# A change to a kernel

A Trainium2 kernel in raw Bass. Each change is traced through the code before it is run; then its result is given, and at the end why.

## The inputs

From the reference program:

~~~python
kernel_name = 'mk_adj_preln_d1_adj_r2_10f0ae'
_drawn_inputs = setup_inputs
def setup_inputs(seed: int=0):
    np.random.seed(seed)
    _w = jnp.asarray
    def _rec_inputs():
        import jax
        import jax.numpy as jnp
        _gk = jax.random.key(seed)
        x = -0.0001538 + 1 * jax.random.normal(jax.random.fold_in(_gk, 1), (128, 128, 384), jnp.float32)
        _w = (1.0 + jnp.arange(128, dtype=jnp.float32)) ** (-0.5)
        _w = _w / _w.mean()
        _pij = jnp.clip(0.125 * _w[:, None] * _w[None, :], 0.0, 1.0)
        _a = jax.random.uniform(jax.random.fold_in(_gk, 2), (128, 128, 128)) < _pij
        _a = jnp.logical_or(_a, jnp.swapaxes(_a, -1, -2))
        _a = jnp.logical_or(_a, jnp.eye(128, dtype=bool))
        _af = _a.astype(jnp.float32)
        _af = _af * jax.random.uniform(jax.random.fold_in(_gk, 3), (128, 128, 128), jnp.float32, 0.05, 4.42607)
        adj = _af
        return (x, adj)
    x, adj = _rec_inputs()
    def _L0_gnn_setup():
        import jax, jax.numpy as jnp
        import numpy as np
        NUM_HEADS = 12
        HIDDEN = 384
        HEAD = HIDDEN // NUM_HEADS
        SCALE = HIDDEN ** (-0.5)
        key = jax.random.key(seed)
        ks = jax.random.split(key, 8)
        B, N = (16, 256)
        std = HIDDEN ** (-0.5)
        return {'x': jax.random.normal(ks[0], (B, N, HIDDEN), dtype=jnp.float32), 'encoding_bias': jax.random.normal(ks[1], (B, N, N), dtype=jnp.float32), 'Wq': jax.random.normal(ks[2], (HIDDEN, HIDDEN), dtype=jnp.float32) * std, 'Wk': jax.random.normal(ks[3], (HIDDEN, HIDDEN), dtype=jnp.float32) * std, 'Wv': jax.random.normal(ks[4], (HIDDEN, HIDDEN), dtype=jnp.float32) * std, 'bv': jax.random.normal(ks[5], (HIDDEN,), dtype=jnp.float32) * 0.01, 'Wo': jax.random.normal(ks[6], (HIDDEN, HIDDEN), dtype=jnp.float32) * std, 'bo': jax.random.normal(ks[7], (HIDDEN,), dtype=jnp.float32) * 0.01}
    _L0_gnn_all = _L0_gnn_setup()
    _L0_gnn_in = {k: v for k, v in _L0_gnn_all.items() if k in ('Wq', 'Wk', 'Wv', 'bv', 'Wo', 'bo')}
    del _L0_gnn_all
    return {'x': x, 'adj': adj, 'L0_gnn_Wq': _L0_gnn_in['Wq'], 'L0_gnn_Wk': _L0_gnn_in['Wk'], 'L0_gnn_Wv': _L0_gnn_in['Wv'], 'L0_gnn_bv': _L0_gnn_in['bv'], 'L0_gnn_Wo': _L0_gnn_in['Wo'], 'L0_gnn_bo': _L0_gnn_in['bo']}
def setup_inputs(seed=0):
    import zlib
    import numpy as np
    out = dict(_drawn_inputs(seed))
    spreads = {}
    factors = {'L0_gnn_Wq': 3.928, 'L0_gnn_Wk': 3.898, 'L0_gnn_bv': 5.599, 'L0_gnn_bo': 6.18}
    for name, (base, spread) in spreads.items():
        noise = np.random.default_rng([zlib.crc32(name.encode()), seed]).standard_normal(out[name].shape)
        drawn = base * np.exp(spread * noise) if base else spread * noise
        out[name] = jnp.asarray(drawn.astype(out[name].dtype))
    for name, factor in factors.items():
        out[name] = (out[name] * factor).astype(out[name].dtype)
    return out
~~~

## The kernel

This version passes the check below.

~~~python
from contextlib import ExitStack
import concourse.bass as bass
from concourse import mybir
F32 = mybir.dt.float32
F32R = mybir.dt.float32r
ALU = mybir.AluOpType
ACT = mybir.ActivationFunctionType
AX_X = mybir.AxisListType.X
HEADS = 12
PAIR = 2
RING = 4
X_RING = 12
V_RING = 8
ASIDE_RING = 3
EPS = 1e-5
DMA = 16
SQUARE = 32
BANKS = 4
USES = ["av", "h_t", "qk0", "o", "qk1", "qk2", "v"]
AHEAD = {"av": -4, "h_t": 4, "o": -4, "v": 2}
EXP_ORDER = [t * 4 + j for half in (0, 2) for t in range(3) for j in (half, half + 1)]
def turn(step, name):
    return step * len(USES) + USES.index(name)
def first_of(step):
    return step - step % PAIR
def attention_layer(nc, x, adj, wq_t, wk_t, wv_t, wo_t, bv, bo, out):
    graphs, nodes, width = x.shape
    head = width // HEADS
    tiles = width // 128
    quads = 128 // head
    scale = float(width) ** -0.5
    squares = nodes // SQUARE
    qk_tiles = 2 * tiles
    halves = 2
    def there(graph):
        return 0 <= graph < graphs
    def landed(graph, ring):
        return DMA * (graph // ring + 1)
    def wait(eng, semaphore, value):
        if value > 0:
            eng.wait_ge(semaphore, value)
    with ExitStack() as ctx:
        def sb(name, shape, dtype=F32):
            return ctx.enter_context(nc.sbuf_tensor(name, [128, *shape], dtype))
        def sem(name):
            return ctx.enter_context(nc.semaphore(name))
        identity = sb("identity", [128])
        minus_half = sb("minus_half", [1])
        minus_one = sb("minus_one", [1])
        eps_column = sb("eps_column", [1])
        bv_rows = sb("bv_rows", [width])
        bo_rows = sb("bo_rows", [width])
        w_names = ["q", "k", "v", "o"]
        w_full = {n: sb(f"w_{n}", [tiles, width]) for n in w_names}
        w_hi = {n: sb(f"w_{n}_hi", [tiles, width], F32R) for n in w_names}
        w_lo = {n: sb(f"w_{n}_lo", [tiles, width], F32R) for n in w_names}
        x_in = sb("x_in", [X_RING, width])
        x_bo = sb("x_bo", [RING, width])
        adj_in = sb("adj_in", [RING, nodes])
        out_rows = sb("out_rows", [RING, width])
        bn_parts = sb("bn_parts", [RING, 6])
        mean_var = sb("mean_var", [RING, 2])
        var_eps = sb("var_eps", [RING, 1])
        minus_mean = sb("minus_mean", [RING, 1])
        rstd = sb("rstd", [RING, 1])
        h_rows = sb("h_rows", [2, width])
        h_hi = sb("h_hi", [2, tiles, PAIR, nodes], F32R)
        h_lo = sb("h_lo", [2, tiles, PAIR, nodes], F32R)
        qk_t = sb("qk_t", [2, qk_tiles, PAIR, nodes])
        v_rows = sb("v_rows", [V_RING, width])
        scores = sb("scores", [2, tiles, quads, nodes])
        minus_max = sb("minus_max", [2, tiles, quads])
        max_abs = sb("max_abs", [2, HEADS])
        probs = sb("probs", [2, HEADS, nodes])
        sums = sb("sums", [2, HEADS])
        inverse = sb("inverse", [2, HEADS])
        factor = sb("factor", [2, HEADS])
        turned = sb("turned", [2, squares, HEADS, SQUARE])
        attn_t = sb("attn_t", [2, squares, HEADS, SQUARE])
        o_hi = sb("o_hi", [2, tiles, nodes], F32R)
        o_lo = sb("o_lo", [2, tiles, nodes], F32R)
        aside = [nc.dram_tensor(f"aside{n}", [128, HEADS * nodes], F32, kind="Internal").ap()
                 for n in range(ASIDE_RING)]
        ps_scores = [ctx.enter_context(nc.psum_tensor(f"ps_scores{j}", [128, 512], F32))
                     for j in range(quads)]
        ps_turn = [ctx.enter_context(nc.psum_tensor(f"ps_turn{n}", [128, 512], F32))
                   for n in range(BANKS)]
        s_weights = {n: sem(f"s_weights_{n}") for n in w_names}
        s_bo = sem("s_bo")
        s_bv = sem("s_bv")
        s_x = [sem(f"s_x{s}") for s in range(X_RING)]
        s_adj = [sem(f"s_adj{s}") for s in range(RING)]
        s_stored = [sem(f"s_stored{s}") for s in range(RING)]
        s_aside = [sem(f"s_aside{s}") for s in range(ASIDE_RING)]
        s_moved = [sem(f"s_moved{s}") for s in range(2)]
        s_blank = sem("s_blank")
        s_constants = sem("s_constants")
        s_small = sem("s_small")
        s_h = sem("s_h")
        s_x_bo = sem("s_x_bo")
        s_attn = sem("s_attn")
        s_h_t = sem("s_h_t")
        s_qk = sem("s_qk")
        s_v = sem("s_v")
        s_scores = sem("s_scores")
        s_av = sem("s_av")
        s_o = sem("s_o")
        s_w_hi = sem("s_w_hi")
        s_h_hi = sem("s_h_hi")
        s_qk_out = sem("s_qk_out")
        s_exp = sem("s_exp")
        s_v_raw = sem("s_v_raw")
        s_o_hi = sem("s_o_hi")
        s_w_lo = sem("s_w_lo")
        s_parts = sem("s_parts")
        s_stats = sem("s_stats")
        s_h_lo = sem("s_h_lo")
        s_v_out = sem("s_v_out")
        s_biased = sem("s_biased")
        s_abs = sem("s_abs")
        s_inverse = sem("s_inverse")
        s_factor = sem("s_factor")
        s_turned = sem("s_turned")
        s_o_lo = sem("s_o_lo")
        s_out = sem("s_out")
        block = ctx.enter_context(nc.Block())
        def rows(dram, graph):
            return dram[bass.ds(graph, 1), :, :].rearrange("g n d -> n (g d)")
        def in_bank(step, name):
            return ps_turn[turn(step, name) % BANKS]
        def by_tile(bank):
            return bank[:, 0:width].rearrange("p (t n) -> p t n", t=tiles)
        @block.sync
        def _(sp):
            def load_x(graph):
                wait(sp, s_x_bo, graph - X_RING + 1)
                place = graph % X_RING
                sp.dma_start(x_in[:, place, :], rows(x, graph)).then_inc(s_x[place], DMA)
            def load_adj(graph):
                wait(sp, s_biased, quads * (graph - RING + 1))
                place = graph % RING
                sp.dma_start(adj_in[:, place, :], rows(adj, graph)).then_inc(s_adj[place], DMA)
            def store(graph):
                place = graph % RING
                sp.wait_ge(s_out, graph + 1)
                sp.dma_start(rows(out, graph), out_rows[:, place, :]).then_inc(s_stored[place], DMA)
            def put_aside(graph):
                place = graph % ASIDE_RING
                sp.wait_ge(s_turned, graph + 1)
                if there(graph - ASIDE_RING):
                    sp.wait_ge(s_moved[(graph - ASIDE_RING) % 2], landed(graph - ASIDE_RING, 2))
                places = aside[place].rearrange("(j a) (i f) -> i a j f", j=squares, i=squares)
                for i in range(squares):
                    sp.dma_start(places[i], turned[i * SQUARE:(i + 1) * SQUARE, graph % 2, :, :, :].rearrange(
                        "a j h n -> a j (h n)")).then_inc(s_aside[place], DMA)
            def step(s):
                if there(s + 3):
                    load_adj(s + 3)
                if there(s - 4):
                    store(s - 4)
                if there(s + 10):
                    load_x(s + 10)
                if there(s - 1):
                    put_aside(s - 1)
            def load_weights(n, w):
                sp.dma_start(w_full[n][:], w.rearrange("(t p) n -> p t n", p=128)).then_inc(s_weights[n], DMA)
            load_x(0)
            load_x(1)
            load_x(2)
            load_weights("q", wq_t)
            load_weights("k", wk_t)
            load_x(3)
            load_weights("v", wv_t)
            sp.dma_start(bv_rows[:], bv.partition_broadcast(128)).then_inc(s_bv, DMA)
            load_x(4)
            load_adj(0)
            load_x(5)
            load_adj(1)
            sp.dma_start(bo_rows[:], bo.partition_broadcast(128)).then_inc(s_bo, DMA)
            load_weights("o", wo_t)
            load_adj(2)
            for graph in range(6, 10):
                load_x(graph)
            for s in range(graphs + 4):
                step(s)
            for place in range(RING):
                sp.wait_ge(s_stored[place], DMA * (graphs // RING))
        @block.gpsimd
        def _(pool):
            def scale_of_h(graph):
                place = graph % RING
                pool.wait_ge(s_stats, graph + 1)
                nc.gpsimd.tensor_tensor(var_eps[:, place, :], mean_var[:, place, 1:2], eps_column[:],
                                        ALU.add).then_inc(s_small, 1)
                nc.gpsimd.tensor_tensor(minus_mean[:, place, :], mean_var[:, place, 0:1], minus_one[:],
                                        ALU.mult).then_inc(s_small, 1)
            def root_of_h(graph):
                place = graph % RING
                pool.wait_ge(s_small, 3 * graph + 2)
                nc.gpsimd.tensor_tensor(rstd[:, place, :], var_eps[:, place, :], minus_half[:],
                                        ALU.pow).then_inc(s_small, 1)
            def make_h(graph):
                pool.wait_ge(s_small, 3 * graph + 3)
                wait(pool, s_h_t, graph - 1)
                nc.gpsimd.tensor_scalar(h_rows[:, graph % 2, :], x_in[:, graph % X_RING, :],
                                        minus_mean[:, graph % RING, :], rstd[:, graph % RING, :],
                                        ALU.add, ALU.mult).then_inc(s_h, 1)
            def add_bo(graph):
                if graph == 0:
                    pool.wait_ge(s_bo, DMA)
                wait(pool, s_out, graph - RING + 1)
                nc.gpsimd.tensor_tensor(x_bo[:, graph % RING, :], x_in[:, graph % X_RING, :], bo_rows[:],
                                        ALU.add).then_inc(s_x_bo, 1)
            def normalise(graph):
                pool.wait_ge(s_factor, graph + 1)
                b = graph % 2
                for t in range(tiles):
                    of = slice(t * quads, (t + 1) * quads)
                    nc.gpsimd.tensor_tensor(
                        probs[:, b, of, :], probs[:, b, of, :],
                        factor[:, b, of].unsqueeze(2).to_broadcast([128, quads, nodes]),
                        ALU.mult).then_inc(s_attn, 1)
            def bias_v(graph):
                if graph == 0:
                    pool.wait_ge(s_bv, DMA)
                pool.wait_ge(s_v_raw, graph + 1)
                nc.gpsimd.tensor_tensor(v_rows[:, graph % V_RING, :], v_rows[:, graph % V_RING, :],
                                        bv_rows[:], ALU.add).then_inc(s_v_out, 1)
            def step(s):
                if there(s - 1):
                    normalise(s - 1)
                if there(s + 6):
                    scale_of_h(s + 6)
                if there(s + 5):
                    make_h(s + 5)
                if there(s + 6):
                    root_of_h(s + 6)
                if there(s - 2):
                    add_bo(s - 2)
                if there(s + 1):
                    bias_v(s + 1)
            nc.gpsimd.memset(identity[:], 0.0).then_inc(s_blank, 1)
            nc.gpsimd.memset(minus_half[:], -0.5).then_inc(s_constants, 1)
            nc.gpsimd.memset(minus_one[:], -1.0).then_inc(s_constants, 1)
            nc.gpsimd.memset(eps_column[:], EPS).then_inc(s_constants, 1)
            pool.wait_ge(s_blank, 1)
            nc.gpsimd.affine_select(out=identity[:], in_=identity[:], compare_op=ALU.not_equal,
                                    fill=1.0, base=0, pattern=[[-1, 128]],
                                    channel_multiplier=1).then_inc(s_constants, 1)
            pool.wait_ge(s_constants, 4)
            for s in range(-6, graphs + 2):
                step(s)
        @block.tensor
        def _(pe):
            def made(step, name):
                if name in AHEAD:
                    return there(step + AHEAD[name])
                return there(first_of(step) + PAIR)
            def bank(s, name):
                before = turn(s, name) - BANKS
                while before >= turn(-4, USES[0]):
                    step, n = before // len(USES), USES[before % len(USES)]
                    if made(step, n):
                        if n == "av":
                            pe.wait_ge(s_o_lo, step + AHEAD[n] + 1)
                        elif n == "o":
                            pe.wait_ge(s_out, step + AHEAD[n] + 1)
                        elif n == "h_t":
                            pe.wait_ge(s_h_lo, step + AHEAD[n] + 1)
                        elif n == "v":
                            pe.wait_ge(s_v_raw, step + AHEAD[n] + 1)
                        else:
                            pe.wait_ge(s_qk_out, tiles * (step + PAIR) + int(n[-1]) + 1)
                        break
                    before -= BANKS
                return in_bank(s, name)
            def split_product(ps, left, right):
                parts = [(0, 0), (0, 1), (1, 0)]
                for t in range(tiles):
                    for n, (a, b) in enumerate(parts):
                        last = nc.tensor.matmul(ps, left(a, t), right(b, t), start=(t == 0 and n == 0),
                                                stop=(t == tiles - 1 and n == len(parts) - 1))
                return last
            def wait_for_weight(graph, n):
                if graph == 0:
                    pe.wait_ge(s_w_lo, w_names.index(n) + 1)
            def transpose_h(s):
                graph = s + AHEAD["h_t"]
                ps = bank(s, "h_t")
                pe.wait_ge(s_h, graph + 1)
                for t in range(tiles):
                    last = nc.tensor.transpose(ps[:, t * nodes:(t + 1) * nodes],
                                               h_rows[:, graph % 2, t * 128:(t + 1) * 128], identity[:])
                last.then_inc(s_h_t, 1)
            def project_qk(s, n):
                first = first_of(s) + PAIR
                tile = s % PAIR * tiles + n
                buffer = first // PAIR % 2
                ps = bank(s, f"qk{n}")
                pe.wait_ge(s_h_lo, first + PAIR)
                name, c = w_names[tile // tiles], tile % tiles
                wait_for_weight(first, name)
                split_product(ps[:, 0:PAIR * nodes],
                              lambda a, t: (w_hi, w_lo)[a][name][:, t, c * 128:(c + 1) * 128],
                              lambda b, t: (h_hi, h_lo)[b][:, buffer, t, :, :]).then_inc(s_qk, 1)
            def project_v(s):
                graph = s + AHEAD["v"]
                buffer = graph // PAIR % 2
                ps = bank(s, "v")
                pe.wait_ge(s_h_lo, graph + 1)
                wait_for_weight(graph, "v")
                split_product(ps[:, 0:width],
                              lambda a, t: (h_hi, h_lo)[a][:, buffer, t, graph % PAIR, :],
                              lambda b, t: (w_hi, w_lo)[b]["v"][:, t, :]).then_inc(s_v, 1)
            def make_scores(graph):
                buffer = graph // PAIR % 2
                pe.wait_ge(s_qk_out, tiles * (first_of(graph) + PAIR))
                for t in range(tiles):
                    for j in range(quads):
                        if t == 0:
                            wait(pe, s_biased, quads * (graph - 1) + j + 1)
                        of = slice(j * head, (j + 1) * head)
                        last = nc.tensor.matmul(ps_scores[j][:, t * nodes:(t + 1) * nodes],
                                                qk_t[of, buffer, t, graph % PAIR, :],
                                                qk_t[of, buffer, tiles + t, graph % PAIR, :],
                                                start=True, stop=True)
                        if t == tiles - 1:
                            last.then_inc(s_scores, 1)
            def attend(s):
                graph = s + AHEAD["av"]
                ps = bank(s, "av")
                pe.wait_ge(s_moved[graph % 2], landed(graph, 2))
                pe.wait_ge(s_v_out, graph + 1)
                for t in range(tiles):
                    for j in range(quads):
                        c = (t * quads + j) * head
                        last = nc.tensor.matmul(ps[j * head:(j + 1) * head, t * nodes:(t + 1) * nodes],
                                                v_rows[:, graph % V_RING, c:c + head],
                                                attn_t[:, graph % 2, :, t * quads + j, :],
                                                start=True, stop=True)
                last.then_inc(s_av, 1)
            def project_out(s):
                graph = s + AHEAD["o"]
                ps = bank(s, "o")
                pe.wait_ge(s_o_lo, graph + 1)
                wait_for_weight(graph, "o")
                split_product(ps[:, 0:width],
                              lambda a, t: (o_hi, o_lo)[a][:, graph % 2, t, :],
                              lambda b, t: (w_hi, w_lo)[b]["o"][:, t, :]).then_inc(s_o, 1)
            def step(s):
                pair_ahead = there(first_of(s) + PAIR)
                if there(s - 4):
                    attend(s)
                if there(s):
                    make_scores(s)
                if there(s + 4):
                    transpose_h(s)
                if pair_ahead:
                    project_qk(s, 0)
                if there(s - 4):
                    project_out(s)
                if pair_ahead:
                    project_qk(s, 1)
                    project_qk(s, 2)
                if there(s + 2):
                    project_v(s)
            pe.wait_ge(s_constants, 4)
            for s in range(-4, graphs + 4):
                step(s)
        @block.scalar
        def _(act):
            def round_weight(n):
                act.wait_ge(s_weights[n], DMA)
                nc.scalar.activation(w_hi[n][:], w_full[n][:], ACT.Copy,
                                     scale=scale if n == "q" else 1.0).then_inc(s_w_hi, 1)
            def round_h(s):
                graph = s + AHEAD["h_t"]
                first = first_of(graph)
                act.wait_ge(s_h_t, graph + 1)
                wait(act, s_qk, tiles * (first - PAIR))
                wait(act, s_v, first - PAIR)
                nc.scalar.activation(h_hi[:, graph // PAIR % 2, :, graph % PAIR, :],
                                     by_tile(in_bank(s, "h_t")), ACT.Relu).then_inc(s_h_hi, 1)
            def copy_qk(s, n):
                first = first_of(s) + PAIR
                tile = s % PAIR * tiles + n
                act.wait_ge(s_qk, tiles * first + tile + 1)
                wait(act, s_scores, quads * (first - PAIR))
                nc.scalar.activation(qk_t[:, first // PAIR % 2, tile, :, :],
                                     in_bank(s, f"qk{n}")[:, 0:PAIR * nodes].rearrange(
                                         "p (g n) -> p g n", g=PAIR),
                                     ACT.Copy).then_inc(s_qk_out, 1)
            def copy_v(s):
                graph = s - 1 + AHEAD["v"]
                act.wait_ge(s_v, graph + 1)
                wait(act, s_av, graph - V_RING + 1)
                nc.scalar.activation(v_rows[:, graph % V_RING, :], in_bank(s - 1, "v")[:, 0:width],
                                     ACT.Copy).then_inc(s_v_raw, 1)
            def exponentials(graph, places):
                b = graph % 2
                for place in places:
                    h = EXP_ORDER[place]
                    if place == 0:
                        wait(act, s_turned, graph - 1)
                    if place % (HEADS // halves) == 0:
                        act.wait_ge(s_biased, quads * graph
                                    + quads // halves * (place // (HEADS // halves) + 1))
                    last = nc.scalar.activation(probs[:, b, h, :], scores[:, b, h // quads, h % quads, :],
                                                ACT.Exp, scale=-1.0,
                                                bias=minus_max[:, b, h // quads, h % quads:h % quads + 1],
                                                accum_out=sums[:, b, h:h + 1])
                    if place == HEADS - 1:
                        last.then_inc(s_exp, 1)
            def fetch(graph):
                b = graph % 2
                place = graph % ASIDE_RING
                act.wait_ge(s_aside[place], squares * landed(graph, ASIDE_RING))
                wait(act, s_av, graph - 1)
                act.dma_start(attn_t[:, b, :, :, :].rearrange("p i h n -> p (i h n)"),
                             aside[place]).then_inc(s_moved[b], DMA)
            def round_o(s):
                graph = s + AHEAD["av"]
                act.wait_ge(s_av, graph + 1)
                wait(act, s_o, graph - 1)
                nc.scalar.activation(o_hi[:, graph % 2, :, :], by_tile(in_bank(s, "av")),
                                     ACT.Copy).then_inc(s_o_hi, 1)
            def step(s):
                pair_ahead = there(first_of(s) + PAIR)
                if there(s - 1):
                    exponentials(s - 1, (11,))
                if there(s - 3):
                    fetch(s - 3)
                if there(s - 4):
                    round_o(s)
                if there(s + 1):
                    copy_v(s)
                if there(s + 4):
                    round_h(s)
                if there(s):
                    exponentials(s, (0,))
                if pair_ahead:
                    copy_qk(s, 0)
                if there(s):
                    exponentials(s, range(1, 7))
                if pair_ahead:
                    copy_qk(s, 1)
                if there(s):
                    exponentials(s, (7, 8))
                if pair_ahead:
                    copy_qk(s, 2)
                if there(s):
                    exponentials(s, (9, 10))
            for s in range(-4, graphs + 4):
                if s < -1:
                    round_weight("qkv"[s + 4])
                step(s)
                if s == 0:
                    round_weight("o")
        @block.vector
        def _(dve):
            def rest_of_weight(n):
                dve.wait_ge(s_w_hi, w_names.index(n) + 1)
                if n == "q":
                    nc.vector.scalar_tensor_tensor(out=w_lo[n][:], in0=w_full[n][:], scalar=scale,
                                                   in1=w_hi[n][:].bitcast(F32), op0=ALU.mult,
                                                   op1=ALU.subtract).then_inc(s_w_lo, 1)
                else:
                    nc.vector.tensor_tensor(w_lo[n][:], w_full[n][:], w_hi[n][:].bitcast(F32),
                                            ALU.subtract).then_inc(s_w_lo, 1)
            def statistics(graph):
                place = graph % X_RING
                dve.wait_ge(s_x[place], landed(graph, X_RING))
                nc.vector.bn_stats(bn_parts[:, graph % RING, :], x_in[:, place, :]).then_inc(s_parts, 1)
            def mean(graph):
                place = graph % RING
                dve.wait_ge(s_parts, graph + 1)
                wait(dve, s_h, graph - RING + 1)
                nc.vector.bn_aggr(mean_var[:, place, :], bn_parts[:, place, :]).then_inc(s_stats, 1)
            def rest_of_h(s):
                graph = s + AHEAD["h_t"]
                of = (slice(None), graph // PAIR % 2, slice(None), graph % PAIR, slice(None))
                dve.wait_ge(s_h_hi, graph + 1)
                nc.vector.scalar_tensor_tensor(
                    out=h_lo[of], in0=by_tile(in_bank(s, "h_t")), scalar=0.0,
                    in1=h_hi[of].bitcast(F32), op0=ALU.max, op1=ALU.subtract).then_inc(s_h_lo, 1)
            def bias_scores(graph, j):
                place = graph % RING
                if j == 0:
                    dve.wait_ge(s_adj[place], landed(graph, RING))
                    wait(dve, s_exp, graph - 1)
                dve.wait_ge(s_scores, quads * graph + j + 1)
                for t in range(tiles):
                    last = nc.vector.tensor_tensor_reduce(
                        out=scores[:, graph % 2, t, j, :], in0=ps_scores[j][:, t * nodes:(t + 1) * nodes],
                        in1=adj_in[:, place, :], scale=-1.0, scalar=3.0e38, op0=ALU.add, op1=ALU.min,
                        accum_out=minus_max[:, graph % 2, t, j:j + 1])
                last.then_inc(s_biased, 1)
            def zero_rows(graph):
                of = scores[:, graph % 2, :, :, :].rearrange("p t j m -> p (t j) m")
                dve.wait_ge(s_biased, quads * (graph + 1))
                nc.vector.tensor_reduce(max_abs[:, graph % 2, :], of, AX_X, ALU.max,
                                        apply_absolute_value=True).then_inc(s_abs, 1)
            def turn_squares(graph):
                b = graph % 2
                dve.wait_ge(s_attn, tiles * (graph + 1))
                if there(graph - 2):
                    dve.wait_ge(s_aside[(graph - 2) % ASIDE_RING], squares * landed(graph - 2, ASIDE_RING))
                nc.vector.transpose(turned[:, b, :, :, :].rearrange("p j h n -> p h j n"),
                                    probs[:, b, :, :].rearrange("p h (j n) -> p h j n", j=squares)
                                    ).then_inc(s_turned, 1)
            def invert(graph):
                b = graph % 2
                dve.wait_ge(s_exp, graph + 1)
                nc.vector.reciprocal(inverse[:, b, :], sums[:, b, :]).then_inc(s_inverse, 1)
            def factors(graph):
                b = graph % 2
                dve.wait_ge(s_inverse, graph + 1)
                dve.wait_ge(s_abs, graph + 1)
                wait(dve, s_attn, tiles * (graph - 1))
                nc.vector.scalar_tensor_tensor(out=factor[:, b, :], in0=max_abs[:, b, :], scalar=0.0,
                                               in1=inverse[:, b, :], op0=ALU.is_gt,
                                               op1=ALU.mult).then_inc(s_factor, 1)
            def rest_of_o(s):
                graph = s + AHEAD["av"]
                dve.wait_ge(s_o_hi, graph + 1)
                nc.vector.tensor_tensor(o_lo[:, graph % 2, :, :], by_tile(in_bank(s, "av")),
                                        o_hi[:, graph % 2, :, :].bitcast(F32),
                                        ALU.subtract).then_inc(s_o_lo, 1)
            def make_out(s):
                graph = s + AHEAD["o"]
                place = graph % RING
                dve.wait_ge(s_o, graph + 1)
                dve.wait_ge(s_x_bo, graph + 1)
                wait(dve, s_stored[place], DMA * (graph // RING))
                nc.vector.tensor_tensor(out_rows[:, place, :], in_bank(s, "o")[:, 0:width],
                                        x_bo[:, place, :], ALU.add).then_inc(s_out, 1)
            def step(s):
                if there(s - 1):
                    invert(s - 1)
                if there(s + 7):
                    statistics(s + 7)
                if there(s - 1):
                    factors(s - 1)
                if there(s + 7):
                    mean(s + 7)
                if there(s - 4):
                    rest_of_o(s)
                if there(s):
                    for j in range(quads):
                        bias_scores(s, j)
                if there(s + 4):
                    rest_of_h(s)
                if there(s - 1):
                    turn_squares(s - 1)
                if there(s - 4):
                    make_out(s)
                if there(s):
                    zero_rows(s)
            def first_statistics(graph):
                statistics(graph)
                mean(graph)
            for graph in range(3):
                first_statistics(graph)
            rest_of_weight("q")
            rest_of_h(-4)
            first_statistics(3)
            first_statistics(4)
            rest_of_weight("k")
            rest_of_h(-3)
            first_statistics(5)
            rest_of_weight("v")
            rest_of_h(-2)
            for s in range(-1, graphs + 4):
                step(s)
                if s == 0:
                    rest_of_weight("o")
_INS = ["x", "adj", "L0_gnn_Wq", "L0_gnn_Wk", "L0_gnn_Wv", "L0_gnn_Wo", "L0_gnn_bv", "L0_gnn_bo"]
def kernel(**inputs):
    import numpy as np
    import concourse.bacc as bacc
    from concourse.bass_utils import run_bass_kernel_spmd
    nc = bacc.Bacc("TRN2", target_bir_lowering=False, num_devices=1)
    arrays, args = {}, []
    for name in _INS:
        a = np.asarray(inputs[name])
        if "_W" in name:
            a = a.T
        a = np.ascontiguousarray(a)
        arrays[f"in_{name}"] = a
        args.append(nc.dram_tensor(f"in_{name}", a.shape, mybir.dt.from_np(a.dtype), kind="ExternalInput").ap())
    shape = inputs["x"].shape
    args.append(nc.dram_tensor("out_rows_dram", shape, F32, kind="ExternalOutput").ap())
    attention_layer(nc, *args)
    r = run_bass_kernel_spmd(nc, [arrays], core_ids=[0])
    return r.results[0]["out_rows_dram"]
~~~

## The check

Each version is built for the chip and then run in the instruction-level simulator with its race detector on. The run must end, and the outputs must be finite and agree with the reference within bounds. A version can fail by a data race, a semaphore race, a deadlock, NaN or inf, wrong values, a read of memory that it has not written, or a refusal by the build. The simulator fills memory that was never written with NaN and refuses most reads of bytes that still belong to an earlier tile.

## Change 1, to the kernel above

~~~diff
--- before.py
+++ after.py
@@ -18,6 +18,8 @@
 BANKS = 4
 USES = ["av", "h_t", "qk0", "o", "qk1", "qk2", "v"]
 AHEAD = {"av": -4, "h_t": 4, "o": -4, "v": 2}
+BY_PE = 2
+LAST_TILES = (0, 2, 1)
 EXP_ORDER = [t * 4 + j for half in (0, 2) for t in range(3) for j in (half, half + 1)]
 def turn(step, name):
     return step * len(USES) + USES.index(name)
@@ -93,6 +95,7 @@
         s_stored = [sem(f"s_stored{s}") for s in range(RING)]
         s_aside = [sem(f"s_aside{s}") for s in range(ASIDE_RING)]
         s_moved = [sem(f"s_moved{s}") for s in range(2)]
+        s_fetched_last = sem("s_fetched_last")
         s_blank = sem("s_blank")
         s_constants = sem("s_constants")
         s_small = sem("s_small")
@@ -123,11 +126,24 @@
         s_turned = sem("s_turned")
         s_o_lo = sem("s_o_lo")
         s_out = sem("s_out")
+        s_last_scaled = sem("s_last_scaled")
+        s_last_t = sem("s_last_t")
+        s_last_dve = sem("s_last_dve")
+        s_last_act = sem("s_last_act")
         block = ctx.enter_context(nc.Block())
         def rows(dram, graph):
             return dram[bass.ds(graph, 1), :, :].rearrange("g n d -> n (g d)")
         def in_bank(step, name):
-            return ps_turn[turn(step, name) % BANKS]
+            if step < graphs:
+                return ps_turn[turn(step, name) % BANKS]
+            begin = turn(graphs - 1, "av") + 1
+            return ps_turn[(begin - step % 2 if name == "av" else begin + 1 + step % 2) % BANKS]
+        def last_av_bank(n):
+            return (in_bank(graphs + 3, "av"), ps_scores[tiles - 1], ps_scores[tiles])[n]
+        def squares_of(bank):
+            return bank[:].rearrange("p (h i a) -> p i h a", h=quads, i=squares)
+        def attn_tile(graph, t):
+            return attn_t[:, graph % 2, :, t * quads:(t + 1) * quads, :]
         def by_tile(bank):
             return bank[:, 0:width].rearrange("p (t n) -> p t n", t=tiles)
         @block.sync
@@ -162,6 +178,12 @@
                     load_x(s + 10)
                 if there(s - 1):
                     put_aside(s - 1)
+            def fetch_last(graph):
+                place = graph % ASIDE_RING
+                sp.wait_ge(s_aside[place], squares * landed(graph, ASIDE_RING))
+                sp.wait_ge(s_av, graph - 1)
+                sp.dma_start(attn_t[:, graph % 2, :, :, :].rearrange("p i h n -> p (i h n)"),
+                             aside[place]).then_inc(s_fetched_last, DMA)
             def load_weights(n, w):
                 sp.dma_start(w_full[n][:], w.rearrange("(t p) n -> p t n", p=128)).then_inc(s_weights[n], DMA)
             load_x(0)
@@ -181,8 +203,13 @@
             load_adj(2)
             for graph in range(6, 10):
                 load_x(graph)
-            for s in range(graphs + 4):
+            for s in range(graphs - BY_PE):
                 step(s)
+            put_aside(graphs - BY_PE - 1)
+            store(graphs - BY_PE - 4)
+            fetch_last(graphs - BY_PE - 1)
+            for graph in range(graphs - BY_PE - 3, graphs):
+                store(graph)
             for place in range(RING):
                 sp.wait_ge(s_stored[place], DMA * (graphs // RING))
         @block.gpsimd
@@ -220,6 +247,13 @@
                         probs[:, b, of, :], probs[:, b, of, :],
                         factor[:, b, of].unsqueeze(2).to_broadcast([128, quads, nodes]),
                         ALU.mult).then_inc(s_attn, 1)
+            def normalise_last(graph, t):
+                pool.wait_ge(s_factor, graph + 1)
+                of = slice(t * quads, (t + 1) * quads)
+                nc.gpsimd.tensor_tensor(
+                    probs[:, graph % 2, of, :], probs[:, graph % 2, of, :],
+                    factor[:, graph % 2, of].unsqueeze(2).to_broadcast([128, quads, nodes]),
+                    ALU.mult).then_inc(s_attn, 1)
             def bias_v(graph):
                 if graph == 0:
                     pool.wait_ge(s_bv, DMA)
@@ -248,8 +282,11 @@
                                     fill=1.0, base=0, pattern=[[-1, 128]],
                                     channel_multiplier=1).then_inc(s_constants, 1)
             pool.wait_ge(s_constants, 4)
-            for s in range(-6, graphs + 2):
+            for s in range(-6, graphs):
                 step(s)
+            add_bo(graphs - 2)
+            add_bo(graphs - 1)
+            normalise_last(graphs - 1, LAST_TILES[-1])
         @block.tensor
         def _(pe):
             def made(step, name):
@@ -257,6 +294,15 @@
                     return there(step + AHEAD[name])
                 return there(first_of(step) + PAIR)
             def bank(s, name):
+                if s >= graphs:
+                    if s - 2 >= graphs:
+                        if name == "av":
+                            pe.wait_ge(s_o_lo, s - 2 + AHEAD[name] + 1)
+                        else:
+                            pe.wait_ge(s_out, s - 2 + AHEAD[name] + 1)
+                    elif name == "o":
+                        pe.wait_ge(s_out, graphs - 4)
+                    return in_bank(s, name)
                 before = turn(s, name) - BANKS
                 while before >= turn(-4, USES[0]):
                     step, n = before // len(USES), USES[before % len(USES)]
@@ -326,19 +372,66 @@
                                                 start=True, stop=True)
                         if t == tiles - 1:
                             last.then_inc(s_scores, 1)
+            def attend_tile(graph, ps, t):
+                for j in range(quads):
+                    c = (t * quads + j) * head
+                    last = nc.tensor.matmul(ps[j * head:(j + 1) * head, t * nodes:(t + 1) * nodes],
+                                            v_rows[:, graph % V_RING, c:c + head],
+                                            attn_t[:, graph % 2, :, t * quads + j, :],
+                                            start=True, stop=True)
+                return last
             def attend(s):
                 graph = s + AHEAD["av"]
                 ps = bank(s, "av")
-                pe.wait_ge(s_moved[graph % 2], landed(graph, 2))
+                if graph < graphs - BY_PE - 1:
+                    pe.wait_ge(s_moved[graph % 2], landed(graph, 2))
+                elif graph < graphs - BY_PE:
+                    pe.wait_ge(s_fetched_last, DMA)
+                else:
+                    pe.wait_ge(s_last_dve, tiles)
                 pe.wait_ge(s_v_out, graph + 1)
                 for t in range(tiles):
-                    for j in range(quads):
-                        c = (t * quads + j) * head
-                        last = nc.tensor.matmul(ps[j * head:(j + 1) * head, t * nodes:(t + 1) * nodes],
-                                                v_rows[:, graph % V_RING, c:c + head],
-                                                attn_t[:, graph % 2, :, t * quads + j, :],
-                                                start=True, stop=True)
+                    last = attend_tile(graph, ps, t)
                 last.then_inc(s_av, 1)
+            def turn_tile(graph, t, ps):
+                for j in range(quads):
+                    last = nc.tensor.transpose(ps[:, j * nodes:(j + 1) * nodes],
+                                               probs[:, graph % 2, t * quads + j, :], identity[:])
+                last.then_inc(s_last_t, 1)
+            def turn_attn(graph):
+                pe.wait_ge(s_biased, quads * graphs)
+                for t in range(tiles):
+                    pe.wait_ge(s_attn, tiles * graph + t + 1)
+                    turn_tile(graph, t, ps_scores[t])
+            def turn_last(graph):
+                for n, t in enumerate(LAST_TILES):
+                    if t == LAST_TILES[-1]:
+                        pe.wait_ge(s_attn, tiles * graph + 1)
+                    else:
+                        pe.wait_ge(s_last_scaled, n + 1)
+                    wait(pe, s_last_dve, n)
+                    turn_tile(graph, t, ps_scores[(n + tiles) % quads])
+            def attend_last(s):
+                graph = s + AHEAD["av"]
+                bank(s, "av")
+                pe.wait_ge(s_v_out, graph + 1)
+                pe.wait_ge(s_last_dve, tiles)
+                for n, t in enumerate(LAST_TILES):
+                    if n % 2:
+                        pe.wait_ge(s_last_dve, tiles + 1)
+                    else:
+                        pe.wait_ge(s_last_act, n // 2 + 1)
+                    attend_tile(graph, last_av_bank(n), t).then_inc(s_av, 1)
+            def project_last(s):
+                graph = s + AHEAD["o"]
+                ps = bank(s, "o")
+                for n, t in enumerate(LAST_TILES):
+                    pe.wait_ge(s_o_lo, graph + n + 1)
+                    for m, (a, b) in enumerate([(0, 0), (0, 1), (1, 0)]):
+                        last = nc.tensor.matmul(ps[:, 0:width], (o_hi, o_lo)[a][:, graph % 2, t, :],
+                                                (w_hi, w_lo)[b]["o"][:, t, :], start=(n == 0 and m == 0),
+                                                stop=(n == tiles - 1 and m == 2))
+                last.then_inc(s_o, 1)
             def project_out(s):
                 graph = s + AHEAD["o"]
                 ps = bank(s, "o")
@@ -365,8 +458,18 @@
                 if there(s + 2):
                     project_v(s)
             pe.wait_ge(s_constants, 4)
-            for s in range(-4, graphs + 4):
+            for s in range(-4, graphs):
                 step(s)
+            attend(graphs)
+            turn_attn(graphs - 2)
+            project_out(graphs)
+            attend(graphs + 1)
+            project_out(graphs + 1)
+            attend(graphs + 2)
+            turn_last(graphs - 1)
+            project_out(graphs + 2)
+            attend_last(graphs + 3)
+            project_last(graphs + 3)
         @block.scalar
         def _(act):
             def round_weight(n):
@@ -424,6 +527,21 @@
                 wait(act, s_o, graph - 1)
                 nc.scalar.activation(o_hi[:, graph % 2, :, :], by_tile(in_bank(s, "av")),
                                      ACT.Copy).then_inc(s_o_hi, 1)
+            def copy_last(graph, n):
+                t = LAST_TILES[n]
+                act.wait_ge(s_last_t, tiles + n + 1)
+                act.wait_ge(s_av, graph - 1)
+                nc.scalar.activation(attn_tile(graph, t), squares_of(ps_scores[(n + tiles) % quads]),
+                                     ACT.Copy).then_inc(s_last_act, 1)
+            def round_last(s):
+                graph = s + AHEAD["av"]
+                for n, t in enumerate(LAST_TILES):
+                    act.wait_ge(s_av, graph + n + 1)
+                    if n == 0:
+                        wait(act, s_o, graph - 1)
+                    nc.scalar.activation(o_hi[:, graph % 2, t, :],
+                                         last_av_bank(n)[:, t * nodes:(t + 1) * nodes],
+                                         ACT.Copy).then_inc(s_o_hi, 1)
             def step(s):
                 pair_ahead = there(first_of(s) + PAIR)
                 if there(s - 1):
@@ -450,12 +568,23 @@
                     copy_qk(s, 2)
                 if there(s):
                     exponentials(s, (9, 10))
-            for s in range(-4, graphs + 4):
+            for s in range(-4, graphs - 1):
                 if s < -1:
                     round_weight("qkv"[s + 4])
                 step(s)
                 if s == 0:
                     round_weight("o")
+            exponentials(graphs - 2, (11,))
+            fetch(graphs - 4)
+            round_o(graphs - 1)
+            exponentials(graphs - 1, range(0, 6))
+            round_o(graphs)
+            exponentials(graphs - 1, range(6, 12))
+            round_o(graphs + 1)
+            copy_last(graphs - 1, 0)
+            copy_last(graphs - 1, 2)
+            round_o(graphs + 2)
+            round_last(graphs + 3)
         @block.vector
         def _(dve):
             def rest_of_weight(n):
@@ -534,6 +663,31 @@
                 wait(dve, s_stored[place], DMA * (graph // RING))
                 nc.vector.tensor_tensor(out_rows[:, place, :], in_bank(s, "o")[:, 0:width],
                                         x_bo[:, place, :], ALU.add).then_inc(s_out, 1)
+            def copy_attn(graph):
+                dve.wait_ge(s_av, graph - 1)
+                for t in range(tiles):
+                    dve.wait_ge(s_last_t, t + 1)
+                    nc.vector.tensor_copy(attn_tile(graph, t), squares_of(ps_scores[t])).then_inc(s_last_dve, 1)
+            def normalise_last(graph, t):
+                dve.wait_ge(s_factor, graph + 1)
+                of = slice(t * quads, (t + 1) * quads)
+                nc.vector.tensor_tensor(
+                    probs[:, graph % 2, of, :], probs[:, graph % 2, of, :],
+                    factor[:, graph % 2, of].unsqueeze(2).to_broadcast([128, quads, nodes]),
+                    ALU.mult).then_inc(s_last_scaled, 1)
+            def copy_last(graph, n):
+                dve.wait_ge(s_last_t, tiles + n + 1)
+                dve.wait_ge(s_av, graph - 1)
+                nc.vector.tensor_copy(attn_tile(graph, LAST_TILES[n]),
+                                      squares_of(ps_scores[(n + tiles) % quads])).then_inc(s_last_dve, 1)
+            def rest_of_last(s):
+                graph = s + AHEAD["av"]
+                for n, t in enumerate(LAST_TILES):
+                    dve.wait_ge(s_o_hi, graph + n + 1)
+                    nc.vector.tensor_tensor(o_lo[:, graph % 2, t, :],
+                                            last_av_bank(n)[:, t * nodes:(t + 1) * nodes],
+                                            o_hi[:, graph % 2, t, :].bitcast(F32),
+                                            ALU.subtract).then_inc(s_o_lo, 1)
             def step(s):
                 if there(s - 1):
                     invert(s - 1)
@@ -570,10 +724,31 @@
             first_statistics(5)
             rest_of_weight("v")
             rest_of_h(-2)
-            for s in range(-1, graphs + 4):
+            for s in range(-1, graphs - 1):
                 step(s)
                 if s == 0:
                     rest_of_weight("o")
+            invert(graphs - 2)
+            factors(graphs - 2)
+            rest_of_o(graphs - 1)
+            for j in range(quads):
+                bias_scores(graphs - 1, j)
+            make_out(graphs - 1)
+            zero_rows(graphs - 1)
+            rest_of_o(graphs)
+            copy_attn(graphs - 2)
+            invert(graphs - 1)
+            factors(graphs - 1)
+            for t in LAST_TILES[:-1]:
+                normalise_last(graphs - 1, t)
+            rest_of_o(graphs + 1)
+            make_out(graphs)
+            copy_last(graphs - 1, 1)
+            rest_of_o(graphs + 2)
+            make_out(graphs + 1)
+            rest_of_last(graphs + 3)
+            make_out(graphs + 2)
+            make_out(graphs + 3)
 _INS = ["x", "adj", "L0_gnn_Wq", "L0_gnn_Wk", "L0_gnn_Wv", "L0_gnn_Wo", "L0_gnn_bv", "L0_gnn_bo"]
 def kernel(**inputs):
     import numpy as np
~~~

### Trace

1. Hunks in order.
 - Constants `BY_PE = 2`, `LAST_TILES = (0, 2, 1)`; five new semaphores.
 - `in_bank` gets a second mapping for steps from `graphs` on; new helpers `last_av_bank`, `squares_of`, `attn_tile`.
 - SP: loop to step 125, then `put_aside(125)`, `store(122)`, `fetch_last(125)`, stores 123 to 127.
 - Pool: loop to 127, then two `add_bo` and one tile of `normalise_last`.
 - PE: `bank` for late steps, `attend` split, transposes of `probs` into `ps_scores`, `attend_last`, `project_last`.
 - ACT and DVE: the last steps written out, with new PSUM copies into `attn_t` and per-tile output rounding.

2. Bank mapping. `begin = 127*7+1 = 890`, so late `av` takes bank 2 (even step) or 1 (odd), and late `o` takes 3 or 0. Regular uses near the end are: step 125 qk0→1, o→2, qk1→3, qk2→0, v→1; step 126 av→2, o→1; step 127 av→1, o→0. Does `attend(128)` enter bank 2 with no wait? `bank` emits none for it. The preceding `project_out(126)` on PE already waited `s_o_lo >= 123`, the last DVE read of step 126's av, and that read came after ACT's through `s_o_hi`.
 For `attend(129)` in bank 1, `project_out(127)` waited `s_o_lo >= 124`. Both late entries are ordered.

3. Late `o`. Step 128 goes to bank 3, last filled by qk1 of step 125. `make_scores(127)` waited `s_qk_out >= 384`, which is every qk copy. Step 129 goes to bank 0, last used by o of step 127, and `pe.wait_ge(s_out, graphs - 4)` is 124, exactly `make_out(127)`. Steps 130 and 131 wait `s_out` 125 and 126, and their av waits `s_o_lo` 125 and 126, each the same bank's occupant two steps earlier.

4. SP coverage. The old loop's `put_aside` ran to graph 127; now step 125 gives 124 and the tail gives 125. `turn_squares(125)` comes from DVE `step(126)`, the last in `range(-1, 127)`, so `s_turned` reaches 126 as needed. Stores: step 125 does 121, then 122, then 123 to 127, so each place collects 32 and the final wait of 512 is met. `load_adj` reaches 127 at s=124.

5. Fetches. ACT's loop ends at s=126 with `fetch(123)`; the tail adds `fetch(124)`. `fetch_last(125)` waits for `s_aside[2]` at 4*16*42 and `s_av >= 124`, meaning graph 123 has finished reading `attn_t[1]`. It uses its own semaphore, so SP and ACT transfers do not mix counts. `attend` selects `s_moved` for 124, `s_fetched_last` for 125 and `s_last_dve >= 3` for 126.

6. Graph 126 through PE. `normalise(126)` is in Pool step 127 and brings `s_attn` from 378 to 381; `turn_attn` waits 379, 380, 381. Are `ps_scores[0..2]` free? `s_biased >= 512` covers all bias reads. `copy_attn` waits `s_av >= 125`, so graph 124 has left `attn_t[0]`; `attend(128)` precedes `turn_attn` on PE, so that wait can be met.
 Layout: a transpose gives keys by queries, head j at columns j*128. `squares_of` views it as i, h, a, and `attn_tile` has shape i, 4 heads, a. The product reads `attn_t[:, b, :, h, :]` as i, a, that is queries. Shapes and order agree.

7. Graph 127 normalising. DVE scales tiles 0 and 2 (`s_last_scaled` 1, 2); Pool scales tile 1, one increment to `s_attn` 382. `turn_last` waits 1, 2, then `3*127+1 = 382`. The slices are disjoint. `exponentials(127, range(0, 6))` and `range(6, 12)` cover every place, and place 0 waits `s_turned >= 126`, protecting the `probs[1]` bytes of graph 125.

8. Banks in `turn_last`: n=0→`ps_scores[3]`, n=1→0, n=2→1. Bank 3 was last read by bias, and banks 0 and 1 by `copy_attn`; PE already passed `s_last_dve >= 3` in `attend(130)`. Copies: ACT handles n=0 and 2 at `s_last_t` 4 and 6, DVE n=1 at 5. All wait `s_av >= 126`, so graph 125 has left `attn_t[1]`.

9. `attend_last` waits act 1, dve 4, act 2, one per tile copied. Its outputs are ps_turn[1], `ps_scores[2]`, `ps_scores[3]`. Could the write into `ps_scores[3]` meet ACT's read of the transpose? `s_last_act >= 1` is that very read's increment. `ps_scores[2]` was released by `copy_attn` tile 2. The Trainium skill's PSUM page makes simultaneous access to one bank and quadrant by two engines an error; these waits separate them.

10. Rounding. `s_av` ends at 127+3 = 130; `round_last` waits 128, 129, 130 with `s_o >= 126` for `o_hi[1]`. `rest_of_last` follows `s_o_hi` 128 to 130, and `project_last` waits `s_o_lo` 128 to 130. Its nine matmuls form one group, `start` only on the first, in ps_turn[0], where no other group is open. The skill's `first_mm` rule is kept. Tile t pairs with weight tile t, so only the summation order changes.

11. Cycle hunt. PE: attend 128, turn_attn, project_out 128, attend and project_out 129, attend 130, turn_last, project_out 130, attend_last, project_last. `turn_attn` needs `s_biased` 512 from DVE, which stands after `rest_of_o(127)`, fed by ACT `round_o(127)`. That needs attend 127. `make_out(127)` needs `project_out(127)`, already issued.
 `project_out(128)` needs `rest_of_o(128)`, hence ACT after exponentials 0 to 5 of graph 127, which need the bias.
 DVE `copy_attn` follows, fed by `turn_attn`. `invert(127)` needs ACT exponentials 6 to 11, which wait only for bias. `rest_of_o(129)` needs attend 129. ACT `copy_last(…, 2)` needs Pool's tile 1, after `s_factor` 128. `add_bo(127)` before it needs `s_out >= 124`, given by `make_out(127)`. `project_out(130)` needs `s_out >= 125` from `make_out(128)`, before DVE's `copy_last`. No cycle appears.

12. Legality. The new Pool operands are SBUF only; PSUM reads are on DVE and ACT with one PSUM input; `attn_t` is fp32, not rounded. Views have three free dimensions, as elsewhere. Operands all begin at partition 0 on DVE. Same-engine chains that matter (`invert` to `factors` through `s_inverse`, `factors` to `normalise_last` through `s_factor >= 128`) carry waits. `copy_last` and `rest_of_last` too wait on their producers' counts.

13. Weighing. No fault was found. The riskiest new access is `attend_last` writing `ps_scores[3]` just after ACT reads it, closed by `pe.wait_ge(s_last_act, n // 2 + 1)`; the unwaited late av is closed by the preceding `project_out` waits. A pass is forecast.

Verdict before the run: it passes the check (chance of passing: 88 in 100).

### Result

The version passed the check. It also gave the right result on a Trainium2 chip.

## Why change 1 passed

A near version failed with a data race:

~~~text
PsumBankConflict: PSUM bank conflict (core 0): Activation READ(ps_turn1) and the earlier PE WRITE(ps_turn1) both use PSUM bank 5, partitions 0-31, and nothing orders them: the earlier instruction is PE instruction #9228 and engine Activation is only synchronized with PE instructions through #9223.
Prior Instruction I-15420 :  PE Matmult wait:S[s_last_act]>=2 out=[dt.float32@ps_turn1_set+128:[[512, 32], [1, 128]]] in=[dt.float32@attn_t_set+1664:[[3072, 128], [384, 4], [1, 32]], dt.float32@v_rows_set+2816:[[3072, 128], [1, 32]]] start_tensor_calc=True stop_tensor_calc=True tile_size=(128, 32) tile_position=(0, 0) 
[cut]
~~~

From that version to this one:

~~~diff
--- before.py
+++ after.py
@@ -139,4 +139,6 @@
             begin = turn(graphs - 1, "av") + 1
             return ps_turn[(begin - step % 2 if name == "av" else begin + 1 + step % 2) % BANKS]
+        def last_av_bank(n):
+            return (in_bank(graphs + 3, "av"), ps_scores[tiles - 1], ps_scores[tiles])[n]
         def squares_of(bank):
             return bank[:].rearrange("p (h i a) -> p i h a", h=quads, i=squares)
@@ -412,6 +414,7 @@
             def attend_last(s):
                 graph = s + AHEAD["av"]
-                ps = bank(s, "av")
+                bank(s, "av")
                 pe.wait_ge(s_v_out, graph + 1)
+                pe.wait_ge(s_last_dve, tiles)
                 for n, t in enumerate(LAST_TILES):
                     if n % 2:
@@ -419,5 +422,5 @@
                     else:
                         pe.wait_ge(s_last_act, n // 2 + 1)
-                    attend_tile(graph, ps, t).then_inc(s_av, 1)
+                    attend_tile(graph, last_av_bank(n), t).then_inc(s_av, 1)
             def project_last(s):
                 graph = s + AHEAD["o"]
@@ -538,5 +541,5 @@
                         wait(act, s_o, graph - 1)
                     nc.scalar.activation(o_hi[:, graph % 2, t, :],
-                                         in_bank(s, "av")[:, t * nodes:(t + 1) * nodes],
+                                         last_av_bank(n)[:, t * nodes:(t + 1) * nodes],
                                          ACT.Copy).then_inc(s_o_hi, 1)
             def step(s):
@@ -683,5 +686,5 @@
                     dve.wait_ge(s_o_hi, graph + n + 1)
                     nc.vector.tensor_tensor(o_lo[:, graph % 2, t, :],
-                                            in_bank(s, "av")[:, t * nodes:(t + 1) * nodes],
+                                            last_av_bank(n)[:, t * nodes:(t + 1) * nodes],
                                             o_hi[:, graph % 2, t, :].bitcast(F32),
                                             ALU.subtract).then_inc(s_o_lo, 1)
~~~

The likeliest break is the per-tile finish of graph 127. In `round_last`, ACT starts as soon as `s_av` reaches `graph + n + 1`, and PE does not wait for that read before issuing the next tile. The line that keeps this safe is `return (in_bank(graphs + 3, "av"), ps_scores[tiles - 1], ps_scores[tiles])[n]`: the three tiles go to ps_turn[1], `ps_scores[2]` and `ps_scores[3]`, so ACT and DVE read one bank while PE fills another.

The near version put all three tiles in `in_bank(s, "av")`. Its message shows a PE Matmult waiting `S[s_last_act]>=2`, writing `ps_turn1_set+128`, which are the tile 1 columns at n=2, against an ACT read of the same bank. The read is likely `round_last` on tile 0, at n=0: the message does not name its tile, but ACT is synchronized only through #9223, five before #9228, and with four matmuls to a tile that is the last matmul of n=0. The columns differ, but the rule goes by bank and partition quadrant: the message says "bank 5, partitions 0-31", and the Trainium skill's PSUM page says disjoint columns still collide.

The borrowed banks are free. `pe.wait_ge(s_last_dve, tiles)` covers the `copy_attn` read of `ps_scores[2]`, and `attend(graphs + 2)` already waited for that value. `s_last_act` at 1 covers ACT's read of `ps_scores[3]`.

The trace in hindsight. The forecast was right. Step 9 decided it: it lists the three output banks and shows that the two borrowed ones had been released. It does not ask what happens between ACT's read of one tile in `round_last` and PE's write of a later one. No semaphore orders those; separate banks do, and the near version failed there. Step 10 follows `s_av` 128 to 130 without that question, so the main risk is closed only by the bank list.

Recounting the bank numbers, the `s_attn` values 379 to 382, the `s_o_lo` values 128 to 130 and the 512 of the final store wait gives the same figures. The pass settles the cycle hunt of step 11 and the late bank entries of steps 2 and 3.

To carry over. When a PSUM result is split into pieces that another engine reads while TensorE writes the next, check that each piece has its own bank or its own partition quadrant of the bank, or that a wait orders the next write after the read; disjoint columns of one bank and quadrant are not enough.
